# A change to a kernel

A Trainium2 kernel in raw Bass for eight cores. Each change is traced through the code before it is run; then its result is given, and at the end why.

## The inputs

From the reference program:

~~~python
kernel_name = 'mk_macaron_d2_jaxref_r4_f19e78'
~~~

The reference program's inputs, by name, type and shape, before any split over the cores:

~~~text
L0_attn_x: float32 [2, 2048, 256]
L0_attn_q_w: float32 [256, 256]
L0_attn_k_w: float32 [256, 256]
L0_attn_v_w: float32 [256, 256]
L0_attn_Wq: float32 [16, 16, 16]
L0_attn_Wk: float32 [16, 16, 16]
L0_attn_g_w: float32 [256, 256]
L0_attn_g_b: float32 [256]
L0_attn_base_decay_logits: float32 [16, 16]
L0_attn_out_w: float32 [256, 256]
L0_attn_out_b: float32 [256]
L0_attn_ln_g: float32 [256]
L0_attn_ln_b: float32 [256]
L0_ffn_Win: float32 [256, 64]
L0_ffn_bin_: float32 [64]
L0_ffn_W1: float32 [64, 16]
L0_ffn_b1: float32 [64, 16]
L0_ffn_W2: float32 [64, 16]
L0_ffn_b2: float32 [64]
L0_ffn_Wout: float32 [64, 256]
L0_ffn_bout: float32 [256]
L1_attn_Wq: float32 [256, 256]
L1_attn_Wk: float32 [256, 256]
L1_attn_Wv: float32 [256, 256]
L1_attn_Wo: float32 [256, 256]
L1_attn_bo: float32 [256]
L1_ffn_wqkv: float32 [2, 256, 1536]
L1_ffn_q_scale: float32 [2, 64]
L1_ffn_k_scale: float32 [2, 64]
L1_ffn_wo: float32 [2, 512, 256]
L1_ffn_ln_g: float32 [2, 256]
L1_ffn_ln_b: float32 [2, 256]
L1_ffn_w1: float32 [2, 256, 1364]
L1_ffn_b1: float32 [2, 1364]
L1_ffn_w2: float32 [2, 682, 256]
L1_ffn_b2: float32 [2, 256]
~~~

## The kernel

This version passes the check below. Parts that the changes do not touch are left out, as marked.

~~~python
from contextlib import ExitStack
import numpy as np
import concourse.bass as bass
from concourse import mybir
ACT = mybir.ActivationFunctionType
ALU = mybir.AluOpType
AX_X = mybir.AxisListType.X
F32 = mybir.dt.float32
BF16 = mybir.dt.bfloat16
F32R = mybir.dt.float32r
I32 = mybir.dt.int32
P = 128
NCORES = 8
BATCHES = 2
B, T, D = 1, 2048, 256
NT = B * T // P
WT = T // P
KD = D // P
G = 4
GT = G * P
NG = NT // G
# ... lines 22 to 30 left out
def pipeline(units, unroll, stages, each_step=None):
    def program(eng):
        last_lag = max(lag for lag, _ in stages)
        for n in range(units + last_lag):
            for lag, stage in stages:
                if 0 <= n - lag < units:
                    stage(n - lag, (n - lag) % unroll)
            if each_step:
                each_step(n)
    return program
def after_first(n):
    return n > 0
def wait_reuse(eng, sem, unit, depth, per=1):
    if unit >= depth:
        eng.wait_ge(sem, (unit - (depth - 1)) * per)
# ... lines 46 to 49 left out
class Sems:
    phases = 0
    def __init__(self, nc):
        self.nc, self.made = nc, []
        Sems.phases += 1
# ... lines 55 to 58 left out
    def close(self):
        self.nc.clear_and_free_semaphores(self.made)
        self.nc.all_engine_barrier()
class LnBuffers:
    def __init__(self, sb, name, g=G):
        self.g = g
        self.parts = sb(f"{name}_ln_parts", [P, 2, g, 6])
        self.mean_var = sb(f"{name}_ln_mv", [P, 2, g, 2])
        self.var_eps = sb(f"{name}_ln_ve", [P, 2, g])
        self.rstd = sb(f"{name}_ln_rstd", [P, 2, g])
class LnSems:
    def __init__(self, S, name="ln"):
        self.parts, self.mean_var, self.var_eps, self.rstd = (
            S(f"{name}_{x}") for x in ("parts", "mean_var", "var_eps", "rstd"))
def ln_stats(nc, dve, b, s, x, n, p):
    for j in range(b.g):
        at = (n * b.g + j) * D
        nc.vector.bn_stats(b.parts[:, p, j, :], x[:, at:at + D]).then_inc(s.parts, 1)
    dve.wait_ge(s.parts, n * b.g + b.g)
    for j in range(b.g):
        nc.vector.bn_aggr(b.mean_var[:, p, j, :], b.parts[:, p, j, :]).then_inc(s.mean_var, 1)
def ln_scale(nc, pool, b, s, consts, n, p, count=None, g=None):
    g = g or b.g
    pool.wait_ge(s.mean_var, count or n * g + g)
    nc.gpsimd.tensor_tensor(b.var_eps[:, p, 0:g], b.mean_var[:, p, 0:g, 1], consts[:, 1, 0:g], ALU.add).then_inc(s.var_eps, 1)
    pool.wait_ge(s.var_eps, n + 1)
    nc.gpsimd.tensor_tensor(b.rstd[:, p, 0:g], b.var_eps[:, p, 0:g], consts[:, 0, 0:g], ALU.pow).then_inc(s.rstd, 1)
def ln_apply(nc, dve, b, s, x, z, n, p, z_ready, slot=None):
    dve.wait_ge(s.rstd, n + 1)
    for j in range(b.g):
        at = (n * b.g + j) * D
        nc.vector.tensor_scalar(z[:, p if slot is None else slot, j, :], x[:, at:at + D], b.mean_var[:, p, j, 0:1],
                                b.rstd[:, p, j:j + 1], ALU.subtract, ALU.mult).then_inc(z_ready, 1)
class KanWeights:
# ... lines 93 to 109 stand in the diff
        self.bias_high = sb_early("bias_high", [NF, D], F32R)
        self.copies = ((self.win[:, :, 0:NF], w["win"]), (self.win[:, :, NF:P], w["win"]),
                       (self.cols[:, :], w["cols"]), (self.wout[0:NF, :], w["wout"]), (self.wout[NF:P, :], w["wout"]),
                       (self.bout[:, :], w["bout"].to_broadcast([NF, D])))
    def load(self, eng, loaded):
        for to, src in self.copies:
            eng.dma_start(to, src).then_inc(loaded, 16)
def token_wise_kan(nc, x, ident, kan, consts, arrived=None, loaded=None, inner=None, prefetch=None):
    NF, HID, ON_PE = kan.NF, kan.HID, kan.ON_PE
# ... lines 119 to 140 stand in the diff
        def first_use(n):
            return loaded is not None and n == 0
        with nc.Block() as block:
            @block.sync
            def _(sp):
                if prefetch:
                    prefetch(sp)
            @block.gpsimd
            def _(pool):
                if enter:
                    enter.clear()
                if loaded is not None:
# ... lines 153 to 159 stand in the diff
                def prepare(n, p):
# ... lines 161 to 166 stand in the diff
                                            ALU.mult).then_inc(rows_ready, 1)
                    dve.wait_ge(arrived[NG], 16)
                    for i in range(ON_PE):
                        nc.vector.tensor_scalar(kan.diagonal[:, i, :], ident[:, :], w2c[:, i:i + 1], None,
                                                ALU.mult).then_inc(diagonal_ready, 1)
                def out_bias(n, p):
                    if not first_use(n):
                        return
                    dve.wait_ge(bias_summed, 1)
                    nc.vector.tensor_tensor(kan.bias_row[:, :], ps_o[0:NF, 1, 0:D], kan.bout[:, :], ALU.add).then_inc(bias_made, 1)
                    dve.wait_ge(bias_high, 3)
# ... lines 178 to 188 stand in the diff
                            dve.wait_ge(g_begun, n + 1)
                        else:
# ... lines 191 to 196 stand in the diff
                        xs = x[:, ds(n * (G * D) + j * 2 * D, 2 * D)]
                        nc.vector.scalar_tensor_tensor(xs, ps_o[:, j, :], 0.5, xs, ALU.mult,
                                                       ALU.add).then_inc(x_done, 1)
# ... lines 200 to 218 stand in the diff
                            act.wait_ge(col_ready, 1)
                        act.wait_ge(s_done, n + 1)
                        for i in range(first, last):
                            if i < ON_PE:
                                wait_reuse(act, g_begun, n, 1)
                            else:
                                if after_first(n):
                                    act.wait_ge(g_step, (n - 1) * STEPS + i - ON_PE + 1)
                            nc.scalar.activation(h[:, i, :], ps_s[:, p, :], ACT.Relu, bias=kan.bias[:, i:i + 1],
                                                 scale=w1c[:, i:i + 1]).then_inc(relu_done, 1)
                    return stage
                def cut_bias(n, p):
                    if not first_use(n):
                        return
                    act.wait_ge(bias_made, 1)
                    act.wait_ge(cleared, 3)
# ... lines 235 to 248 stand in the diff
                            last = nc.tensor.transpose(ps_t[:, k, j * P:(j + 1) * P],
                                                       z[:, p, j, k * P:(k + 1) * P], ident[:, :])
                    last.then_inc(z_turned, 1)
                def sum_bias(n, p):
# ... lines 253 to 268 stand in the diff
                    if n >= 2:
                        pe.wait_ge(g_step, (n - 2) * STEPS + 1)
                    for i in range(ON_PE):
                        pe.wait_ge(relu_done, n * HID + i + 1)
                        last = nc.tensor.matmul(ps_g[:, p, :], kan.diagonal[:, i, :], h[:, i, :],
                                                start=(i == 0), stop=(i == ON_PE - 1))
                    last.then_inc(g_begun, 1)
                def outwards(n, p):
# ... lines 277 to 291 stand in the diff
        S.close()
class MemoryWeights:
    LOADS = 9
    def __init__(self, nc, c, w, ident):
        sb = lambda name, shape, dt=F32: c.enter_context(nc.sbuf_tensor("mem_" + name, shape, dt))
        self.rope = w["rope"]
        self.proj = sb("proj", [P, KD, 4, D])
        self.rank = sb("rank", [P, 8, P])
        self.cols = sb("cols", [P, 4 + 2 * B])
        self.ident = ident
        self.own = sb("own", [P, 32])
        self.causal = sb("causal", [P, P], I32)
        self.out_w = sb("out_w", [P, 2, D])
        self.rows = sb("rows", [P, 3, D])
        self.copies = [(self.proj[:, :, :, :], w["proj"]), (self.rank[:, :, :], w["rank"]), (self.cols[:, :], w["cols"]),
                       (self.own[:, :], w["own"]), (self.causal[:, :], w["causal"]), (self.out_w[:, :, :], w["out_w"])] + [
                       (self.rows[:, i, :], w[name].to_broadcast([P, D])) for i, name in enumerate(("out_b", "ln_g", "ln_b"))]
    def load(self, eng, loaded):
        for to, src in self.copies:
            eng.dma_start(to, src).then_inc(loaded, 16)
CL, SL = 32, 8
CT, TILES, STATES = P // CL, T // P, 16
DECAY_MIN = 1e-8
def decay_memory(nc, x, ident, consts, w, loaded, W):
    DH = 16
    with ExitStack() as c:
        sb = lambda name, shape, dt=F32: c.enter_context(nc.sbuf_tensor("mem_" + name, shape, dt))
# ... lines 319 to 322 left out
        z = sb("z", [P, NG, G, D])
# ... lines 324 to 331 left out
        with ExitStack() as c2:
            sb2 = lambda name, shape, dt=F32: c2.enter_context(nc.sbuf_tensor("mem_" + name, shape, dt))
            ps = lambda name, n: c2.enter_context(nc.psum_tensor("mem_" + name, [P, n, 512], F32))
            rank, cols = w.rank, w.cols
            proj_cut = [sb2(f"proj_{part}", [P, KD, 4, D], F32R) for part in ("high", "low")]
            rope = sb2("rope", [P, 2, 2, GT])
            ln = LnBuffers(sb2, "mem")
            zT = [sb2(f"zT_{part}", [P, 2, KD, GT], F32R) for part in ("high", "low")]
# ... lines 340 to 342 left out
            ps_t, ps_q, ps_r, ps_v, = ps("pt", KD), ps("pq", 2), ps("pr", 2), ps("pv", 2)
# ... lines 344 to 348 left out
            stats = LnSems(S)
            z_ready, z_turned, zT_high, zT_low = S("z_ready"), S("z_turned"), S("zT_high"), S("zT_low")
            qk_done, roped, rank_done, rank_out = S("qk_done"), S("roped"), S("rank_done"), S("rank_out")
            gv_done, gate_ready, v_copied = S("gv_done"), S("gate_ready"), S("v_copied")
            with nc.Block() as block:
                @block.sync
                def _(sp):
                    def load_rope(n, p):
                        wait_reuse(sp, roped, n, 2, 8)
                        at = n % (NG // B)
                        sp.dma_start(rope[:, p, :, :], w.rope[:, :, ds(at * GT, GT)]).then_inc(rope_in[p], 16)
# ... lines 360 to 362 left out
                def _(pool):
                    def add_biases(n, p):
                        row = lambda i: w.rows[:, i, :].unsqueeze(1).to_broadcast([P, G, D])
                        pool.wait_ge(z_ready, n * G + G)
                        xs = x[:, n * G * D:(n + 1) * G * D].rearrange("p (g d) -> p g d", d=D)
                        nc.gpsimd.tensor_tensor(xs, xs, row(2), ALU.add).then_inc(x_biased, 1)
                        pool.wait_ge(z_turned, n + 1)
# ... lines 370 to 377 left out
                    def tables(n, p):
# ... lines 379 to 386 left out
                        for e in range(2):
                            for i in range(SL):
                                src = powers[:, :, i - half] if i >= half else inverse[:, :, half - 1 - i]
                                nc.gpsimd.tensor_scalar(tq[:, :, e, i], src, cols[:, 2 + 2 * B + e:3 + 2 * B + e], None,
                                                        ALU.mult).then_inc(tables_step, 1)
                    pool.wait_ge(loaded, 16 * w.LOADS)
# ... lines 393 to 397 left out
                def _(act):
                    act.wait_ge(loaded, 16 * w.LOADS)
                    for k in range(KD):
                        nc.scalar.activation(proj_cut[0][:, k, :, :], w.proj[:, k, :, :], ACT.Identity).then_inc(proj_high, 1)
                    nc.scalar.activation(decay[:, :], cols[:, 2:2 + 2 * B], ACT.Sigmoid).then_inc(decay_a, 1)
                    def turned(n, p):
                        wait_reuse(act, gv_done, n, 2, 4)
                        act.wait_ge(z_turned, n + 1)
                        for k in range(KD):
                            nc.scalar.activation(zT[0][:, p, k, :], ps_t[:, k, :], ACT.Identity).then_inc(zT_high, 1)
                    def gates(n, p):
                        for hf in range(2):
                            act.wait_ge(gv_done, n * 4 + hf + 1)
                            wait_reuse(act, rank_out, n, 1, 4)
                            nc.scalar.activation(gate[:, hf, :], ps_v[:, hf, :], ACT.Sigmoid,
                                                 bias=cols[:, hf:hf + 1]).then_inc(gate_ready, 1)
                        for i in range(2):
                            act.wait_ge(gv_done, n * 4 + i + 3)
                            nc.scalar.activation(v_tok[:, n * G + 2 * i:n * G + 2 * i + 2, :].rearrange("p t d -> p (t d)"),
                                                 ps_v[:, i, :], ACT.Identity).then_inc(v_copied, 1)
                    pipeline(NG, 2, [(2, turned), (3, gates)])(act)
                @block.vector
                def _(dve):
                    def normalise(n, p):
                        ln_apply(nc, dve, ln, stats, x, z, n, p, z_ready, n)
                    def cut_proj(n, p):
                        for k in range(KD if n == 0 else 0):
                            dve.wait_ge(proj_high, k + 1)
                            nc.vector.tensor_tensor(proj_cut[1][:, k, :, :], w.proj[:, k, :, :], proj_cut[0][:, k, :, :],
                                                    ALU.subtract).then_inc(proj_low, 1)
                    def cut_z(n, p):
                        for k in range(KD):
                            dve.wait_ge(zT_high, n * KD + k + 1)
                            nc.vector.tensor_tensor(zT[1][:, p, k, :], ps_t[:, k, :], zT[0][:, p, k, :],
                                                    ALU.subtract).then_inc(zT_low, 1)
                    def turn_qk(m):
                        def stage(n, p):
# ... lines 435 to 438 left out
                            for cs in range(2):
                                nc.vector.tensor_tensor(qc[:, m, cs, :], ps_q[:, m % 2, :], rope[:, p, cs, :],
                                                        ALU.mult).then_inc(roped, 1)
                        return stage
                    def ranks(m):
                        def stage(n, p):
# ... lines 445 to 449 left out
                            else:
                                dve.wait_ge(gate_ready, n * 2 + 2)
                                nc.vector.scalar_tensor_tensor(k_g[:, ds(n * GT + hf * B * T, GT)], ps_r[:, m % 2, :],
                                                               DH ** -0.5, gate[:, hf, :], ALU.mult,
                                                               ALU.mult).then_inc(rank_out, 1)
# ... lines 455 to 531 left out
def turn_group(nc, ps_t, z, ident, p, g=G):
# ... lines 533 to 536 left out
def memory_scan(nc, W, q_r, k_g, v_tok, tables, zeroed, w, y):
# ... lines 538 to 540 left out
    with ExitStack() as c:
        sb = lambda name, shape, dt=F32: c.enter_context(nc.sbuf_tensor("scan_" + name, shape, dt))
# ... lines 543 to 547 left out
        ps_a = [c.enter_context(nc.psum_tensor(f"scan_pa{g}", [P, HALVES, 2, P], F32)) for g in range(4)]
        ps_t = c.enter_context(nc.psum_tensor("scan_pt", [P, 512], F32))
        ps_u = c.enter_context(nc.psum_tensor("scan_pu", [P, 512], F32))
        ps_y = c.enter_context(nc.psum_tensor("scan_py", [P, 2, 512], F32))
        S = Sems(nc)
        q_ready, k_ready, qh_ready, v_ready, vb_ready = (S(x) for x in ("q_ready", "k_ready", "qh_ready", "v_ready", "vb_ready"))
        turned, kT_ready, a_done, a_out, u_done, u_ready = (
# ... lines 555 to 558 left out
        with nc.Block() as block:
# ... lines 560 to 564 left out
            def _(pool):
# ... lines 566 to 583 left out
                def part_v(n, p):
                    for e in range(2):
                        cols = lambda a: a.rearrange("p (g e d) -> p g e d", e=2, d=16)[:, :, e, :]
# ... lines 587 to 646 left out
            def _(pe):
# ... lines 648 to 675 left out
                def outputs(n, p):
# ... lines 677 to 683 left out
                    for h in range(HALVES):
# ... lines 685 to 689 left out
                        for ch in range(CT):
                            for g in range(4):
                                rows = slice(32 * g, 32 * g + 32)
                                cols = slice(h * P + ch * CL, h * P + (ch + 1) * CL)
# ... lines 694 to 699 left out
def memory_out(nc, x, consts, y, z, w):
    g, BANKS = 2, 4
    ng = NT // g
    with ExitStack() as c:
        sb = lambda name, shape, dt=F32: c.enter_context(nc.sbuf_tensor("mo_" + name, shape, dt))
        ln = LnBuffers(sb, "mo", g)
        hres = sb("hres", [P, 3, g * D])
        t2 = sb("t2", [P, 2, g, D])
        ps_o = c.enter_context(nc.psum_tensor("mo_po", [P, BANKS, g * D], F32))
        S = Sems(nc)
        out_done, h_done, t2_done, x_done = (S(name) for name in ("out_done", "h_done", "t2_done", "x_done"))
        s = LnSems(S)
        with nc.Block() as block:
# ... lines 713 to 727 left out
            def _(dve):
# ... lines 729 to 734 left out
                def stats(n, p):
# ... lines 736 to 759 left out
IN = HL * DL
MT = 6
# ... lines 762 to 764 left out
class Groups:
    def __init__(self, size):
        self.size = size
        self.before = [sum(size[:n]) for n in range(len(size) + 1)]
        self.halves = [(many + 1) // 2 for many in size]
        self.halves_before = [sum(self.halves[:n]) for n in range(len(size) + 1)]
        self.of_tile = [n for n, many in enumerate(size) for _ in range(many)]
def local_transformer(nc, x, inner, ident, consts, w, W, masks, nt, skip, sizes, store, stored, again):
    groups = Groups(sizes)
    with ExitStack() as c:
        late = c.enter_context(nc.sbuf_tensor(f"late_{Sems.phases}", [P, (nt - skip) * P], F32))
# ... lines 776 to 787 left out
class LateNorm:
    def __init__(self, nc, sb, S, inner, late, shifted, consts, first, groups):
        self.nc, self.inner, self.late, self.shifted, self.consts = nc, inner, late, shifted, consts
        self.first, self.groups = first, groups
        g = max(groups.size)
        self.parts = sb("parts", [P, 2, g, 12])
        self.ln = LnBuffers(sb, "mlp", g)
        self.s = LnSems(S)
    def sides(self, n, j):
        tile = self.groups.before[n] + j
        at = tile_at(self.first + tile)
        return self.inner[:, at:at + P], self.late[:, tile * P:(tile + 1) * P]
    def stats(self, dve, n, p):
# ... lines 801 to 810 left out
class EnterInner:
    def __init__(self, nc, sb, S, x, inner, consts, g):
        self.nc, self.x, self.inner, self.consts, self.g = nc, x, inner, consts, g
        self.ln = LnBuffers(sb, "in", g)
        self.minus_mean = sb("in_minus_mean", [P, 2, g])
        self.shift = sb("in_shift", [P, 2, g])
        self.s = LnSems(S, "in_ln")
        self.neg_done, self.shift_ready, self.z_done = S("in_neg_done"), S("in_shift_ready"), S("in_z_done")
    def clear(self):
        self.nc.gpsimd.memset(self.inner[:, 0:D], 0.0)
    def stats(self, dve, n, p):
        wait_reuse(dve, self.shift_ready, n, 2)
        ln_stats(self.nc, dve, self.ln, self.s, self.x, n, p)
    def scale(self, pool, n, p):
        nc, ln, g = self.nc, self.ln, self.g
# ... lines 826 to 841 left out
    own, before = n % 3, (n - 1) % 3
    return min(own, before), max(own, before), 2 if n == 0 else 0 if own < before else 1
class WeightLoad:
    COLS, RING = 512, 3
    def __init__(self, nc, S, stage, tag, matrices, steps):
        self.nc, self.stage, self.pieces = nc, stage, []
        for high, low, src in matrices:
            for a in range(0, src.shape[1], self.COLS):
                b = a + self.COLS
                self.pieces.append((high[:, a:b], low[:, a:b], src[:, a:b]))
        self.per_step = -(-len(self.pieces) // steps)
        self.arrived = [S(f"{tag}_in{i}") for i in range(self.RING)]
        self.high_ready, self.low_ready = S(f"{tag}_high"), S(f"{tag}_low")
# ... lines 855 to 861 left out
    def high(self, act, n):
        for i, r, high, _, _ in self.of_step(n):
            act.wait_ge(self.arrived[r], i // self.RING * 16 + 16)
            self.nc.scalar.activation(high, self.stage[:, r, :], ACT.Identity).then_inc(self.high_ready, 1)
    def low(self, dve, n):
        for i, r, high, low, _ in self.of_step(n):
# ... lines 868 to 870 left out
        for i, r, high, low, _ in self.of_step(n):
# ... lines 872 to 875 left out
class LocalWeights:
    def __init__(self, nc, c, w):
        self.nc, self.c, self.w = nc, c, w
    def two(self, name, cols):
        return [self.c.enter_context(self.nc.sbuf_tensor(f"lw_{name}_{part}", [P, cols], F32R, side="right"))
                for part in ("high", "low")]
    def place_attention(self):
        self.stage = self.c.enter_context(
            self.nc.sbuf_tensor("lw_stage", [P, WeightLoad.RING, WeightLoad.COLS], F32, side="right"))
# ... lines 885 to 895 left out
def window_attention(nc, inner, ident, consts, w, W, layer, masks, first, nt, skip, late, shifted, groups, norm):
# ... lines 897 to 900 left out
    with ExitStack() as c:
        sb = lambda name, shape, dt=F32: c.enter_context(nc.sbuf_tensor(tag + name, shape, dt))
# ... lines 903 to 906 left out
        hT = [sb(f"hT_{part}", [P, 4, KD, P + 4], F32R) for part in ("high", "low")]
# ... lines 908 to 914 left out
        turned = sb("turned", [P, 2, IN])
        qk = sb("qk", [P, 2, 2, IN])
        v = sb("v", [P, 4, IN])
        qT = [sb(f"qT_{part}", [P, 4, P], F32R) for part in ("high", "low")]
        kT = [sb(f"kT_{part}", [P, 4, 3, P], F32R) for part in ("high", "low")]
# ... lines 920 to 925 left out
        oT = [sb(f"oT_{part}", [P, 4, P], F32R) for part in ("high", "low")]
        ps = lambda name: c.enter_context(nc.psum_tensor(tag + name, [P, 512], F32))
        ps_qk = [ps("ps_q"), ps("ps_k")]
        ps_s = [ps("ps_s0"), ps("ps_s1")]
        ps_p = [ps("ps_p0"), ps("ps_p1")]
        ps_hv = ps("ps_hv")
        ps_o = ps("ps_o")
        S = Sems(nc)
        load = W.mlp(S, layer, nt - 1)
        table_arrived = [S(f"table_in{i}") for i in range(3)]
        loaded, cleared, table_ready = S("loaded"), S("cleared"), S("table_ready")
# ... lines 937 to 942 left out
        s_done, max_done, nmx_ready, exp_done = S("s_done"), S("max_done"), S("nmx_ready"), S("exp_done")
# ... lines 944 to 953 left out
        with nc.Block() as block:
# ... lines 955 to 1069 left out
            def _(dve):
# ... lines 1071 to 1111 left out
                def cut_qk(n, u):
                    for i, part in enumerate((qT, kT)):
                        high, low = (a[:, :, :] if i == 0 else a[:, :, n % 3, :] for a in part)
# ... lines 1115 to 1146 left out
                def residual(n, u):
# ... lines 1148 to 1157 left out
            def _(pe):
# ... lines 1159 to 1192 left out
                def scores(half):
                    def stage(n, u):
# ... lines 1195 to 1200 left out
                        low, high, _ = key_slots(n)
# ... lines 1202 to 1223 left out
                def weigh(*js):
                    def stage(n, u):
# ... lines 1226 to 1228 left out
                        low, high, _ = key_slots(n)
# ... lines 1230 to 1255 left out
PARTS_OF = ((0, 0), (0, 1), (1, 0))
def add_products(nc, out, pairs):
    for i, (lhs, rhs) in enumerate(pairs):
        last = nc.tensor.matmul(out, lhs, rhs, start=(i == 0), stop=(i == len(pairs) - 1))
    return last
def gated_mlp(nc, inner, ident, consts, w, W, layer, following, first, groups, late, norm, finish):
# ... lines 1262 to 1264 left out
    HID = 682
    LAST, A_ROW = HID - (MT - 1) * P, P // 2
    RING = MT + MT // 2
    tag = f"gm{Sems.phases}_"
    with ExitStack() as c:
        sb = lambda name, shape, dt=F32: c.enter_context(nc.sbuf_tensor(tag + name, shape, dt))
        ps = lambda name, n: c.enter_context(nc.psum_tensor(tag + "ps_" + name, [P, n, 512], F32))
        w1 = [part[:, :].rearrange("p (k m) -> p k m", k=KD) for part in W.w1]
        w2 = W.w2
        cols = sb("cols", [P, 2 * KD + 2 * MT])
        z = sb("z", [P, 2, g, D])
        zT = sb("zT", [P, KD, gt])
        zT_cut = [sb(f"zT_{part}", [P, 2, KD, gt], F32R) for part in ("high", "low")]
# ... lines 1278 to 1280 left out
        u_cut = [sb(f"u_{part}", [P, RING, gt], F32R) for part in ("high", "low")]
        ps_t, ps_g, ps_a, ps_o = ps("t", KD), ps("g", 2), ps("a", 2), ps("o", half)
        S = Sems(nc)
# ... lines 1284 to 1287 left out
        z_ready, z_turned, zT_ready = S("z_ready"), S("z_turned"), S("zT_ready")
        g_done, a_done, gelu_ready, u_ready = S("g_done"), S("a_done"), S("gelu_ready"), S("u_ready")
        out_done, inner_done = S("out_done"), S("inner_done")
        ring = lambda n, m: (n * MT + m) % RING
        u_slot = lambda m: m % 3 if m < MT - 1 else 3
        at = lambda n, j: tile_at(first + groups.before[n] + j)
        with nc.Block() as block:
# ... lines 1295 to 1314 left out
            def _(dve):
                dve.wait_ge(ones_set, 1)
                def cut_z(n, p):
                    for k in range(KD):
                        dve.wait_ge(z_high, n * KD + k + 1)
                        nc.vector.tensor_tensor(zT_cut[1][:, p, k, 0:width(n)], zT[:, k, 0:width(n)], zT_cut[0][:, p, k, 0:width(n)],
                                                ALU.subtract).then_inc(z_low, 1)
                def stats(n, p):
                    if n:
                        norm.stats(dve, n, p)
                def normalise(n, p):
                    wait_reuse(dve, z_turned, n, 2)
                    dve.wait_ge(norm.s.rstd, n + 1)
                    for j in range(groups.size[n]):
                        for i, side in enumerate(norm.sides(n, j)):
                            nc.vector.tensor_scalar(z[:, p, j, i * P:i * P + P], side,
                                                    norm.ln.mean_var[:, p, j, 0:1], norm.ln.rstd[:, p, j:j + 1],
                                                    ALU.subtract, ALU.mult).then_inc(z_ready, 1)
# ... lines 1333 to 1356 left out
                def residual(n, p):
# ... lines 1358 to 1372 left out
            def _(act):
                act.wait_ge(cols_in, 16)
                nc.scalar.activation(gelu_table[:, :], consts[:, 0, 0:1], ACT.Gelu)
                def turned(n, p):
# ... lines 1377 to 1441 left out
CUTS = 2
# ... lines 1443 to 1445 left out
class FullWeights:
    def __init__(self, nc, c):
        self.wo = c.enter_context(nc.sbuf_tensor("full_wo", [P, KD, D], F32))
        self.bo = c.enter_context(nc.sbuf_tensor("full_bo", [P, D], F32))
def attention_inputs(nc, x, x_own, ident, consts, w, q_parts, k_parts, v_all, x_dram, x_stored, own, full, wo_in):
# ... lines 1451 to 1453 left out
    before = [sum(tiles[:u]) for u in range(units + 1)]
# ... lines 1455 to 1458 left out
    with ExitStack() as c:
        sb = lambda name, shape, dt=F32: c.enter_context(nc.sbuf_tensor("ai_" + name, shape, dt))
        ps = lambda name, n: c.enter_context(nc.psum_tensor("ai_ps_" + name, [P, n, 512], F32))
        wp = sb("wp", [P, KD, 3, D])
        ln = LnBuffers(sb, "ai", G)
        z = sb("z", [P, 2, G, D])
        zT = sb("zT", [P, KD, before[units] * P])
        parts = sb("parts", [P, 2, 2, CUTS, GT], F32R)
        ps_t, ps_q, ps_v = ps("t", KD), ps("q", 4), ps("v", 2)
        S = Sems(nc)
        loaded, rows_in, gathered, s = S("loaded"), S("rows_in"), S("gathered"), LnSems(S)
        z_ready, z_turned, zT_ready = S("z_ready"), S("z_turned"), S("zT_ready")
# ... lines 1471 to 1477 left out
        with nc.Block() as block:
# ... lines 1479 to 1509 left out
            def _(act):
                def turned(u, p):
# ... lines 1512 to 1533 left out
            def _(dve):
                def statistics(u, p):
# ... lines 1536 to 1542 left out
                def normalise(u, p):
                    wait_reuse(dve, z_turned, u, 2)
                    dve.wait_ge(s.rstd, u + 1)
                    for j in range(tiles[u]):
                        nc.vector.tensor_scalar(z[:, p, j, :], source(u, j), ln.mean_var[:, p, j, 0:1],
                                                ln.rstd[:, p, j:j + 1], ALU.subtract, ALU.mult).then_inc(z_ready, 1)
                def cut(u, p):
                    for m in range(2):
                        at = u * 2 + m
                        dve.wait_ge(top_ready, at + 1)
                        top, low = (parts[:, p, m, i, 0:width(u)] for i in range(CUTS))
# ... lines 1554 to 1594 left out
def attention_heads(nc, ident, q_parts, k_parts, v_all, o_all):
    COLS = 512
    KC = T // COLS
    QH = QN // 2
# ... lines 1599 to 1601 left out
    RING = PM * QN // COLS
    EXP_ROWS, MAX_ROWS = slice(0, DEPTH_S + CUTS), slice(UPPER, UPPER + DEPTH_S)
    with ExitStack() as c:
        sb = lambda name, shape, dt=F32: c.enter_context(nc.sbuf_tensor("ah_" + name, shape, dt))
# ... lines 1606 to 1618 left out
        ps_s = [c.enter_context(nc.psum_tensor(f"ah_ps_s{i}", [P, COLS], F32)) for i in range(3)]
        ps_o = c.enter_context(nc.psum_tensor("ah_ps_o", [P, COLS], F32))
        S = Sems(nc)
# ... lines 1622 to 1625 left out
        s_done, p_ready, pv_done, num_ready = (S(y) for y in ("s_done", "p_ready", "pv_done", "num_ready"))
# ... lines 1627 to 1629 left out
        with nc.Block() as block:
# ... lines 1631 to 1699 left out
            def _(dve):
                turned = ps_o[:, 0:QH].rearrange("p (j e c r) -> p j e c r", j=3, e=2, c=2)
# ... lines 1702 to 1725 left out
                def max_low(n, u):
                    dve.wait_ge(m2_high, n + 1)
                    nc.vector.scalar_tensor_tensor(m2[:, :, 1], mtop[:, u, :], -1.0, m2[:, :, 0], ALU.mult,
                                                   ALU.subtract).then_inc(m2_low, 1)
# ... lines 1730 to 1738 left out
            def _(pe):
# ... lines 1740 to 1751 left out
                def for_exp(i):
                    def stage(n, u):
# ... lines 1754 to 1764 left out
                        last.then_inc(s_done, 1)
                    return stage
                def weigh(pair):
# ... lines 1768 to 1798 left out
def attention_out(nc, x, inner, ident, consts, full, wo_in, o_all, keep_first):
    with ExitStack() as c:
        sb = lambda name, shape, dt=F32: c.enter_context(nc.sbuf_tensor("ao_" + name, shape, dt))
        ps = lambda name, n: c.enter_context(nc.psum_tensor("ao_ps_" + name, [P, n, 512], F32))
# ... lines 1803 to 1805 left out
        ps_t, ps_o = ps("t", 2 * KD), ps("o", 2 * B)
        S = Sems(nc)
# ... lines 1808 to 1810 left out
        o_turned, oT_ready, out_done, out_ready, x_done = (
            S(y) for y in ("o_turned", "oT_ready", "out_done", "out_ready", "x_done"))
        with nc.Block() as block:
# ... lines 1814 to 1821 left out
            def _(pe):
# ... lines 1823 to 1831 left out
                def project(n, p):
                    pe.wait_ge(oT_ready, n * KD + KD)
                    wait_reuse(pe, out_ready, n, 2, B)
                    for b in range(B):
                        for t in range(2):
                            at = (t * B + b) * P
                            for k in range(KD):
                                last = nc.tensor.matmul(ps_o[:, p * B + b, t * D:(t + 1) * D], oT[:, p, k, at:at + P],
                                                        wo[:, k, :], start=(k == 0), stop=(k == KD - 1))
                        last.then_inc(out_done, 1)
                pipeline((QT // 2), 2, [(1, project), (0, turn)])(pe)
            @block.scalar
            def _(act):
                def turned(n, p):
                    wait_reuse(act, out_done, n, 2, B)
                    act.wait_ge(o_turned, n + 1)
                    for k in range(KD):
                        nc.scalar.activation(oT[:, p, k, :], ps_t[:, p * KD + k, 0:2 * P], ACT.Identity).then_inc(oT_ready, 1)
                pipeline((QT // 2), 2, [(0, turned), (1, lambda n, p: enter.apply(act, n, p))])(act)
            @block.vector
            def _(dve):
                dve.wait_ge(wo_in, 32)
                def add(n, p):
                    for b in range(B):
                        dve.wait_ge(out_done, n * B + b + 1)
                        wait_reuse(dve, x_done, n, 2, B)
                        nc.vector.tensor_tensor(out[:, p * B + b, :].rearrange("p (t d) -> p t d", t=2),
                                                ps_o[:, p * B + b, :].rearrange("p (t d) -> p t d", t=2),
# ... lines 1860 to 1865 left out
                def enter_stats(n, p):
                    dve.wait_ge(x_done, n * B + B)
                    enter.stats(dve, n, p)
                pipeline(QT // 2, 2, [(0, add), (0, enter_stats)])(dve)
                first = inner[:, tile_at(0):tile_at(0) + D]
                dve.wait_ge(keep_in, 16)
                dve.wait_ge(enter.z_done, 1)
                nc.vector.tensor_scalar(first, first, keep[:, :], None, ALU.mult)
        S.close()
def build(nc, ins, out):
    Sems.phases = 0
    x_stored, out_stored = nc.alloc_semaphore("x_stored"), nc.alloc_semaphore("out_stored")
    with ExitStack() as c:
        rows_own = c.enter_context(nc.sbuf_tensor("rows_own", [P, QT], I32))
        ident = c.enter_context(nc.sbuf_tensor("identity", [P, P], F32))
        consts = c.enter_context(nc.sbuf_tensor("consts", [P, 3, 16], F32))
        x = c.enter_context(nc.sbuf_tensor("x_tiles", [P, NT * D], F32))
        rows = lambda dram: dram.rearrange("(n p) d -> p n d", p=P)
        of = lambda prefix: {k[2:]: v for k, v in ins.items() if k.startswith(prefix)}
        x_dram = nc.dram_tensor("x_before_attention", [T, D], F32).ap()
# ... lines 1886 to 1893 stand in the diff
        memory_loaded = S_memory("memory_loaded")
        with nc.Block() as block:
            @block.sync
            def _(sp):
                for n in range(NG):
                    sp.dma_start(x[:, n * G * D:(n + 1) * G * D].rearrange("p (n d) -> p n d", d=D),
                                 rows(ins["x"])[:, n * G:(n + 1) * G, :]).then_inc(arrived[n], 16)
                    if n == 0:
                        sp.dma_start(ident[:, :], ins["ident"]).then_inc(arrived[NG], 16)
            @block.scalar
            def _(act):
                kan.load(act, kan_loaded)
            @block.gpsimd
            def _(pool):
                nc.gpsimd.memset(consts[:, 0, :], -0.5)
                nc.gpsimd.memset(consts[:, 1, :], EPS)
                nc.gpsimd.memset(consts[:, 2, :], -1.0)
# ... lines 1911 to 1916 stand in the diff
        c_memory.close()
        W.place_mlp()
        inner = c.enter_context(nc.sbuf_tensor("inner", [P, (NT + 1) * D], F32))
        token_wise_kan(nc, x, ident, kan, consts, None, None, inner)
        local_transformer(nc, x, inner, ident, consts, {**of("l_"), "table": ins["l_table_all"]}, W,
                          [ins["l_mask"]] * 2, NT, 0, [LG] * (NT // LG), rows(x_dram), x_stored, True)
        x_own = c.enter_context(nc.sbuf_tensor("x_own", [P, QT * D], F32))
        with ExitStack() as c_full:
            o_all = c_full.enter_context(nc.sbuf_tensor("o_all", [P, QT * D], F32))
            v_all = c_full.enter_context(nc.sbuf_tensor("v_all", [P, NU * WT * DF], F32))
            full = FullWeights(nc, c_full)
            S_full = Sems(nc)
            wo_in = S_full("wo_in")
            attention_inputs(nc, x, x_own, ident, consts, of("f_"), q_parts, k_parts, v_all, x_dram, x_stored,
                             (rows_own, ins["rows_own"]), full, wo_in)
            attention_heads(nc, ident, q_parts, k_parts, v_all, o_all)
            attention_out(nc, x_own, inner, ident, consts, full, wo_in, o_all, ins["keep_first"])
            S_full.close()
        local_transformer(nc, x_own, inner, ident, consts, {**of("l_"), "table": ins["l_table_own"]}, W,
                          [ins["l_mask_own"], ins["l_mask"]], QT, HALO_TILES, OWN_GROUPS, rows(out), out_stored, False)
def by_block(w, k=P):
    return np.ascontiguousarray(w.reshape(-1, k, w.shape[-1]).transpose(1, 0, 2))
def kan_arrays(Win, bin_, W1, b1, W2, b2, Wout, bout):
    halves = lambda a: np.ascontiguousarray(a.reshape(64, 2, 8).transpose(1, 0, 2).reshape(P, 8))
    twice = lambda a: np.concatenate([a, a])[:, None]
    cols = np.concatenate([twice(bin_), twice(b2), halves(W1), halves(b1), halves(W2)], 1)
    return {"k_win": by_block(Win), "k_cols": cols, "k_wout": Wout, "k_bout": bout[None, :]}
def memory_arrays(q_w, k_w, v_w, Wq, Wk, g_w, g_b, base_decay_logits, out_w, out_b, ln_g, ln_b):
    proj = np.stack([by_block(a.T) for a in (q_w, k_w, v_w, g_w)], 2)
    rank = np.zeros((P, 8, P), np.float32)
    for m, (w, hf) in enumerate(((Wq, 0), (Wq, 1), (Wk, 0), (Wk, 1))):
# ... lines 1948 to 1954 left out
    cols = np.concatenate([halves(g_b), np.repeat(halves(base_decay_logits.reshape(-1)), B, 1), parity], 1)
    own = (row[:, None] // 16 % 2 == np.arange(32)[None, :] // 16).astype(np.float32)
    causal = ((row[:, None] // CL == row[None, :] // CL) & (row[:, None] <= row[None, :])).astype(np.int32)
    return {"m_proj": proj, "m_rank": rank, "m_cols": cols, "m_rope": rope_table(), "m_own": own, "m_causal": causal,
# ... lines 1959 to 1966 left out
def local_arrays(wqkv, q_scale, k_scale, wo, ln_g, ln_b, w1, b1, w2, b2):
# ... lines 1968 to 1971 left out
    last = 5 * P
# ... lines 1973 to 1980 left out
    cols = np.zeros((2, P, 4 + 12), np.float32)
# ... lines 1982 to 2010 left out
    own, before = np.where(j <= i, 0, far), np.where(j >= i, 0, far)
# ... lines 2012 to 2037 left out
def kernel(**inputs):
# ... lines 2039 to 2047 left out
    for name, a in own.items():
        ins[name] = nc.dram_tensor(f"in_{name}_dram", a.shape, mybir.dt.from_np(a.dtype), kind="ExternalInput").ap()
# ... lines 2050 to 2055 left out
~~~

## The check

Each version is built for the chip and then run in the instruction-level simulator with its race detector on. The run must end, and the outputs must be finite and agree with the reference within bounds. A version can fail by a data race, a semaphore race, a deadlock, NaN or inf, wrong values, a read of memory that it has not written, or a refusal by the build. The simulator fills memory that was never written with NaN and refuses most reads of bytes that still belong to an earlier tile.

## Change 1, to the kernel above

~~~diff
--- before.py
+++ after.py
@@ -93,17 +93,23 @@
     NF, HID = 64, 8
     ON_PE = 3
     LOADS = 6
-    def __init__(self, nc, c, c_early, w):
+    def __init__(self, nc, c, w):
+        self.nc, self.w = nc, w
         sb = lambda name, shape, dt=F32: c.enter_context(nc.sbuf_tensor("kan_" + name, shape, dt))
-        sb_early = lambda name, shape, dt=F32: c_early.enter_context(nc.sbuf_tensor("kan_" + name, shape, dt))
         NF, HID = self.NF, self.HID
-        self.win = sb("win", [P, KD, P])
-        self.wout = sb("wout", [P, D])
+        self.win_cut = [sb(f"win_{part}", [P, KD, P], F32R) for part in ("high", "low")]
+        self.wout_cut = [sb(f"wout_{part}", [P, D], F32R) for part in ("high", "low")]
         self.cols = sb("cols", [P, 2 + 3 * HID])
         self.bias = sb("bias", [P, HID])
         self.diagonal = sb("diagonal", [P, self.ON_PE, P])
         self.out_bias = sb("out_bias", [NF, 2, D], F32R)
         self.ones = sb("ones", [NF, P], F32R)
+    def place_early(self, c_early):
+        nc, w = self.nc, self.w
+        sb_early = lambda name, shape, dt=F32: c_early.enter_context(nc.sbuf_tensor("kan_" + name, shape, dt))
+        NF = self.NF
+        self.win = sb_early("win", [P, KD, P])
+        self.wout = sb_early("wout", [P, D])
         self.b2_rows = sb_early("b2_rows", [NF, P])
         self.bout = sb_early("bout", [NF, D])
         self.bias_row = sb_early("bias_row", [NF, D])
@@ -119,22 +125,25 @@
     with ExitStack() as c:
         sb = lambda name, shape, dt=F32: c.enter_context(nc.sbuf_tensor(f"ff{Sems.phases}_{name}", shape, dt))
         ps = lambda name, n: c.enter_context(nc.psum_tensor(f"ff{Sems.phases}_{name}", [P, n, 512], F32))
-        win, wout, cols = kan.win, kan.wout, kan.cols
+        win, wout, cols = kan.win_cut, kan.wout_cut, kan.cols
         b_in, b_2 = cols[:, 0:1], cols[:, 1:2]
         w1c, b1c, w2c = (cols[:, 2 + HID * i:2 + HID * (i + 1)] for i in range(3))
         ln = LnBuffers(sb, "k")
         z = sb("kan_z", [P, 2, G, D])
-        zT = sb("kan_zT", [P, 2, KD, GT])
+        zT = [sb(f"kan_zT_{part}", [P, 2, KD, GT], F32R) for part in ("high", "low")]
         h = sb("kan_h", [P, HID, GT])
         g = sb("kan_g", [P, 2, GT])
+        g_cut = [sb(f"kan_g_{part}", [P, 2, GT], F32R) for part in ("high", "low")]
         ps_t, ps_s, ps_g, ps_o = ps("kan_pt", KD), ps("kan_ps", 2), ps("kan_pg", 2), ps("kan_po", 2)
         S = Sems(nc)
         rows_ready, bias_summed, bias_made, bias_high, bias_ready = (
             S("rows_ready"), S("bias_summed"), S("bias_made"), S("bias_high"), S("bias_ready"))
         cleared, col_ready, diagonal_ready = S("cleared"), S("col_ready"), S("diagonal_ready")
         stats = LnSems(S)
-        z_ready, z_turned, zT_ready = S("z_ready"), S("z_turned"), S("zT_ready")
+        weights_high, weights_low = S("weights_high"), S("weights_low")
+        z_ready, z_turned, zT_high, zT_low = S("z_ready"), S("z_turned"), S("zT_high"), S("zT_low")
         s_done, relu_done, g_begun, g_step = S("s_done"), S("relu_done"), S("g_begun"), S("g_step")
+        g_high, g_low = S("g_high"), S("g_low")
         out_done, x_done = S("out_done"), S("x_done")
         enter = EnterInner(nc, sb, S, x, inner, consts, G) if inner is not None else None
         STEPS = HID - ON_PE
@@ -153,7 +162,14 @@
                     nc.gpsimd.memset(kan.out_bias[:, :, :].bitcast(F32), 0.0).then_inc(cleared, 1)
                     nc.gpsimd.memset(kan.ones[:, :].bitcast(F32), 1.0).then_inc(cleared, 1)
                     nc.gpsimd.memset(kan.b2_rows[:, :], 1.0).then_inc(cleared, 1)
-                pipeline(NG, 2, [(0, lambda n, p: ln_scale(nc, pool, ln, stats, consts, n, p))] +
+                def normalise(n, p):
+                    wait_reuse(pool, z_turned, n, 2)
+                    pool.wait_ge(stats.rstd, n + 1)
+                    for j in range(G):
+                        at = (n * G + j) * D
+                        nc.gpsimd.tensor_scalar(z[:, p, j, :], x[:, at:at + D], ln.mean_var[:, p, j, 0:1],
+                                                ln.rstd[:, p, j:j + 1], ALU.subtract, ALU.mult).then_inc(z_ready, 1)
+                pipeline(NG, 2, [(0, lambda n, p: ln_scale(nc, pool, ln, stats, consts, n, p)), (0, normalise)] +
                          ([(6, lambda n, p: enter.scale(pool, n, p))] if enter else []))(pool)
             @block.vector
             def _(dve):
@@ -161,6 +177,9 @@
                     if not first_use(n):
                         return
                     dve.wait_ge(loaded, 16 * kan.LOADS)
+                    dve.wait_ge(weights_high, 2)
+                    nc.vector.tensor_tensor(win[1][:, :, :], kan.win[:, :, :], win[0][:, :, :], ALU.subtract).then_inc(weights_low, 1)
+                    nc.vector.tensor_tensor(wout[1][:, :], kan.wout[:, :], wout[0][:, :], ALU.subtract).then_inc(weights_low, 1)
                     nc.vector.scalar_tensor_tensor(kan.bias[:, :], w1c, b_in, b1c, ALU.mult, ALU.add).then_inc(col_ready, 1)
                     dve.wait_ge(cleared, 3)
                     nc.vector.tensor_scalar(kan.b2_rows[:, :], kan.b2_rows[:, :], cols[0:NF, 1:2], None,
@@ -178,11 +197,13 @@
                     for i in range(2):
                         nc.vector.tensor_tensor(kan.out_bias[32:33, i, :], kan.bias_row[32:33, :], kan.bias_high[32:33, :],
                                                 ALU.subtract).then_inc(bias_ready, 1)
-                def normalise(n, p):
-                    wait_reuse(dve, z_turned, n, 2)
-                    ln_apply(nc, dve, ln, stats, x, z, n, p, z_ready)
+                def cut_z(n, p):
+                    for k in range(KD):
+                        dve.wait_ge(zT_high, n * KD + k + 1)
+                        nc.vector.tensor_tensor(zT[1][:, p, k, :], ps_t[:, k, :], zT[0][:, p, k, :], ALU.subtract).then_inc(zT_low, 1)
                 def weigh(n, p):
-                    wait_reuse(dve, out_done, n, 2, 2)
+                    if n >= 2:
+                        dve.wait_ge(g_high, n - 1)
                     for i in range(STEPS):
                         dve.wait_ge(relu_done, n * HID + ON_PE + i + 1)
                         if i == 0:
@@ -191,6 +212,9 @@
                             dve.wait_ge(g_step, n * STEPS + i)
                         nc.vector.scalar_tensor_tensor(g[:, p, :], h[:, ON_PE + i, :], w2c[:, ON_PE + i:ON_PE + i + 1],
                                                        g[:, p, :] if i else ps_g[:, p, :], ALU.mult, ALU.add).then_inc(g_step, 1)
+                def cut_g(n, p):
+                    dve.wait_ge(g_high, n + 1)
+                    nc.vector.tensor_tensor(g_cut[1][:, p, :], g[:, p, :], g_cut[0][:, p, :], ALU.subtract).then_inc(g_low, 1)
                 def residual(n, p):
                     for j in range(2):
                         dve.wait_ge(out_done, n * 2 + j + 1)
@@ -200,19 +224,30 @@
                 def statistics(n, p):
                     if arrived:
                         dve.wait_ge(arrived[n], 16)
+                    wait_reuse(dve, z_ready, n, 2, G)
                     ln_stats(nc, dve, ln, stats, x, n, p)
                 def enter_stats(n, p):
                     dve.wait_ge(x_done, n * 2 + 2)
                     enter.stats(dve, n, p)
-                pipeline(NG, 2, [(0, statistics), (0, prepare), (1, normalise), (2, out_bias), (3, weigh), (4, residual)] +
+                pipeline(NG, 2, [(0, statistics), (0, prepare), (2, cut_z), (2, out_bias), (3, weigh), (4, residual), (3, cut_g)] +
                          ([(5, enter_stats)] if enter else []))(dve)
             @block.scalar
             def _(act):
+                def cut_weights(n, p):
+                    if not first_use(n):
+                        return
+                    act.wait_ge(loaded, 16 * kan.LOADS)
+                    nc.scalar.activation(win[0][:, :, :], kan.win[:, :, :], ACT.Identity).then_inc(weights_high, 1)
+                    nc.scalar.activation(wout[0][:, :], kan.wout[:, :], ACT.Identity).then_inc(weights_high, 1)
                 def turned(n, p):
                     wait_reuse(act, s_done, n, 2)
                     act.wait_ge(z_turned, n + 1)
                     for k in range(KD):
-                        nc.scalar.activation(zT[:, p, k, :], ps_t[:, k, :], ACT.Identity).then_inc(zT_ready, 1)
+                        nc.scalar.activation(zT[0][:, p, k, :], ps_t[:, k, :], ACT.Identity).then_inc(zT_high, 1)
+                def high_g(n, p):
+                    wait_reuse(act, out_done, n, 2, 2)
+                    act.wait_ge(g_step, n * STEPS + STEPS)
+                    nc.scalar.activation(g_cut[0][:, p, :], g[:, p, :], ACT.Identity).then_inc(g_high, 1)
                 def relus(first, last):
                     def stage(n, p):
                         if first_use(n):
@@ -235,14 +270,14 @@
                     for i in range(2):
                         nc.scalar.activation(kan.out_bias[0:1, i, :], kan.bias_row[0:1, :], ACT.Identity).then_inc(bias_high, 1)
                     nc.scalar.activation(kan.bias_high[32:33, :], kan.bias_row[32:33, :], ACT.Identity).then_inc(bias_high, 1)
-                pipeline(NG, 2, [(2, turned), (3, relus(0, HID)), (2, cut_bias)] +
+                pipeline(NG, 2, [(0, cut_weights), (2, turned), (3, relus(0, HID)), (3, high_g), (2, cut_bias)] +
                          ([(7, lambda n, p: enter.apply(act, n, p))] if enter else []))(act)
             @block.tensor
             def _(pe):
                 if arrived:
                     pe.wait_ge(arrived[NG], 16)
                 def turn(n, p):
-                    wait_reuse(pe, zT_ready, n, 1, KD)
+                    wait_reuse(pe, zT_low, n, 1, KD)
                     pe.wait_ge(z_ready, n * G + G)
                     for j in range(G):
                         for k in range(KD):
@@ -253,16 +288,14 @@
                     if not first_use(n):
                         return
                     pe.wait_ge(rows_ready, 1)
-                    nc.tensor.matmul(ps_o[:, 1, 0:D], kan.b2_rows[:, :], wout[0:NF, :], start=True, stop=True).then_inc(bias_summed, 1)
+                    nc.tensor.matmul(ps_o[:, 1, 0:D], kan.b2_rows[:, :], kan.wout[0:NF, :], start=True, stop=True).then_inc(bias_summed, 1)
                 def project(n, p):
                     if first_use(n):
-                        pe.wait_ge(loaded, 16 * kan.LOADS)
+                        pe.wait_ge(weights_low, 2)
                     wait_reuse(pe, relu_done, n, 2, HID)
-                    pe.wait_ge(zT_ready, n * KD + KD)
-                    for k in range(KD):
-                        last = nc.tensor.matmul(ps_s[:, p, :], win[:, k, :], zT[:, p, k, :],
-                                                start=(k == 0), stop=(k == KD - 1))
-                    last.then_inc(s_done, 1)
+                    pe.wait_ge(zT_low, n * KD + KD)
+                    add_products(nc, ps_s[:, p, :], [(win[i][:, k, :], zT[j][:, p, k, :])
+                                                     for k in range(KD) for i, j in PARTS_OF]).then_inc(s_done, 1)
                 def begin(n, p):
                     if first_use(n):
                         pe.wait_ge(diagonal_ready, ON_PE)
@@ -277,15 +310,17 @@
                     if first_use(n):
                         pe.wait_ge(bias_ready, 2)
                         pe.wait_ge(bias_high, 3)
-                    pe.wait_ge(g_step, n * STEPS + STEPS)
+                    pe.wait_ge(g_low, n + 1)
                     for j in range(G):
                         if j % 2 == 0:
                             if after_first(n):
                                 pe.wait_ge(x_done, (n - 1) * 2 + j // 2 + 1)
                             nc.tensor.matmul(ps_o[:, j // 2, :], kan.ones[:, :], kan.out_bias[:, :, :].rearrange("p i d -> p (i d)"),
                                              start=True, stop=False)
-                        last = nc.tensor.matmul(ps_o[:, j // 2, (j % 2) * D:(j % 2 + 1) * D],
-                                                g[:, p, j * P:(j + 1) * P], wout[:, :], start=False, stop=(j % 2 == 1))
+                        for i, (a, b) in enumerate(PARTS_OF):
+                            last = nc.tensor.matmul(ps_o[:, j // 2, (j % 2) * D:(j % 2 + 1) * D],
+                                                    g_cut[a][:, p, j * P:(j + 1) * P], wout[b][:, :], start=False,
+                                                    stop=(j % 2 == 1 and i == 2))
                         if j % 2 == 1:
                             last.then_inc(out_done, 1)
                 pipeline(NG, 2, [(1, sum_bias), (1, turn), (2, project), (3, begin), (4, outwards)])(pe)
@@ -1886,8 +1921,10 @@
         q_parts = nc.dram_tensor("q_parts", [NU, CUTS, DF, QN], F32).ap()
         k_parts = nc.dram_tensor("k_parts", [NU, CUTS, DF, T], F32).ap()
         c_memory = c.enter_context(ExitStack())
-        kan = KanWeights(nc, c, c_memory, of("k_"))
+        kan = KanWeights(nc, c, of("k_"))
         memory = MemoryWeights(nc, c_memory, of("m_"), ident)
+        c_early = c.enter_context(ExitStack())
+        kan.place_early(c_early)
         S_memory, S = Sems(nc), Sems(nc)
         arrived = [S(f"x_in{n}") for n in range(NG)] + [S("ident_in")]
         kan_loaded = S("kan_loaded")
@@ -1911,6 +1948,7 @@
         token_wise_kan(nc, x, ident, kan, consts, arrived, kan_loaded,
                        prefetch=lambda sp: memory.load(sp, memory_loaded))
         S.close()
+        c_early.close()
         W = LocalWeights(nc, c, of("l_"))
         decay_memory(nc, x, ident, consts, memory, memory_loaded, W)
         S_memory.close()
~~~

### Trace

1. The hunks, in order:
- KanWeights: `win_cut` and `wout_cut` (F32R high/low) become persistent. The raw `win` and `wout` move to `place_early`, with `b2_rows`, `bout`, `bias_row`, `bias_high` and the `copies` tuple.
- `token_wise_kan` buffers: `zT` becomes a high/low pair and `g_cut` is new. Semaphores `weights_high/low`, `zT_high/low` and `g_high/low` replace `zT_ready`.
- Pool gains `normalise`, and DVE loses it. DVE gains the weight lows, `cut_z` and `cut_g`, and `weigh` waits on `g_high`.
- `statistics` gains a `z_ready` wait.
- ACT gains `cut_weights` and `high_g`, and `turned` writes `zT[0]`.
- PE: `turn` and `project` wait on `zT_low`, `outwards` on `g_low`, and products use PARTS_OF.
- build: `c_early` opens after the memory weights and closes before `LocalWeights`.

2. Lifetimes. Do `copies` and the second call see valid names? The unprinted-in-hunk lines `self.copies = (...)` follow `bias_high`, so they now sit in `place_early`, where `w` and `NF` are set and `self.cols` already exists. `place_early` runs before `kan.load`. The count is 2+1+2+1 = 6 = LOADS. The second call has `loaded=None`, so `first_use` is false and raw `kan.win`/`kan.wout` are never read. It reads `win_cut`/`wout_cut`, held by `c`. Their bytes were written in call one.

3. Is the stack order kept? Allocation runs kan (c), memory (c_memory), early, then the ff buffers. The ff buffers close first, then early, then later memory. `token_wise_kan` ends in `S.close()` with `all_engine_barrier`, so `decay_memory` may reuse the early bytes. The prefetch DMAs still in flight target memory tensors, which stay allocated.

4. Space. `zT` grows 8192 B and `g_cut` adds 8192 B. The persistent part grows 2048+2048-1024-1024 = 2048 B. Call one holds x 16 KiB, z 8, zT 16, h 16, g 4, g_cut 8, memory weights about 18 and early about 6, far under 208 KiB. Later phases carry these persistent 2048 B; their totals cannot be formed from the printed lines. PSUM stays at 2+2+2+2 = 8 banks.

5. Weights cut. ACT waits `loaded` 96 and writes `win[0]` and `wout[0]`. DVE waits `loaded` and `weights_high` 2, then writes the lows. PE waits `weights_low` 2 in `project(0)`, which implies the highs. `outwards` is later in the PE stream. `sum_bias` reads raw `kan.wout` after `rows_ready`, which DVE raises after its `loaded` wait. Closed.

6. Pool `normalise(n)`: does it read unfinished statistics? `ln_scale` on Pool waits `mean_var` n*4+4, and `normalise` waits `stats.rstd` n+1, so the Pool-to-Pool read has the semaphore the Trainium skill (GPSIMD Engine Reference) asks for between Q7 cores. x of group n has arrived, since DVE waited `arrived[n]` before bn_stats, and `mean_var` carries that. All operands are fp32 SBUF, with no PSUM, so they are legal on Pool.

7. Buffer reuse in LN. Does `statistics(2)` overwrite slot 0 under the Pool's read? It waits `z_ready` >= (2-1)*4 = 4, all four tiles of unit 0. For n=3 it waits 8. `rstd[p]` is rewritten only after `mean_var` of n, which follows that wait. `z[:, p]` is guarded by `z_turned` >= n-1. Residual writes x group n after `out_done` for n, which descends from `z_ready`, `z_turned`, zT, s and relus. That orders Pool's reads of x before DVE's write.

8. `ps_t` and zT. ACT reads bank k and raises `zT_high`; DVE `cut_z` waits n*2+k+1 and then reads bank k while ACT may read bank k+1. The banks differ, as `ps_t` has one bank per k. PE `turn(n)` waits `zT_low` >= n*2, after both readers. `zT[0][p]` at n=2 waits `s_done` >= 1, which covers PE's reads, and DVE's read through `zT_low`. `zT[1][p]` inherits this through `zT_high`.

9. The removed `out_done` wait in `weigh`. PE no longer reads `g`; the readers besides `weigh` itself are ACT `high_g` and DVE `cut_g`. `weigh(2)` waits `g_high` >= 1, covering `high_g(0)`. Is `cut_g(0)` done? `weigh(2)` at i=0 also waits `g_begun` 3, raised by `begin(2)` at PE step 5. PE passed `g_low` >= 1 in `outwards(0)` at step 4, so `cut_g(0)` has completed. The same holds at `weigh(3)`: `outwards(1)` and `begin(3)` are at steps 5 and 6, in that order.

10. `g_cut`. `high_g(2)` waits `out_done` >= 2, the end of unit 0's products, and `out_done` implies `g_low` 1, so `cut_g(0)` no longer reads `g_cut[0]`. `cut_g(2)` waits `g_high` 3, which follows the same wait, so `g_cut[1][0]` is free. RAW: `high_g(n)` waits `g_step` 5n+5; `cut_g(n)` waits `g_high` n+1, which implies `g_step`.

11. Deadlock, first trips. Step 0: DVE `prepare` waits `weights_high` 2; ACT step 0 needs only `loaded`. Step 2: DVE `statistics(2)` waits `z_ready` 4, and Pool unit 0 needs only `mean_var` 4. `cut_z(0)` waits ACT `turned(0)`, which waits PE `turn(0)` at step 1. `out_bias(0)` raises `bias_made` before waiting `bias_high`; ACT reaches `cut_bias(0)` after `turned(0)` only. PE `turn(1)` waits `zT_low` 2, raised by `cut_z(0)`. No cycle.

12. Step 3: DVE runs `statistics(3)` (needs `z_ready` 8 from Pool unit 1), `cut_z(1)`, `weigh(0)`, `cut_g(0)`. ACT runs `turned(1)`, `relus(0)`, `high_g(0)`. PE runs `turn(2)` (needs `zT_low` 4 from `cut_z(1)`, ahead of `weigh(0)`), `project(1)`, `begin(0)`. Pool `normalise(2)` needs `z_turned` 1. `high_g(0)` needs `g_step` 5, and `weigh(0)` needs relus and `g_begun` 1. All come in order.

13. Step 4: residual(0) stands before `cut_g(1)` on DVE. It waits `outwards(0)`, which follows `turn(3)`, `project(2)`, `begin(1)` on PE. `begin(1)` needs `relus(1)`, which needs `g_begun` 1 and `g_step` up to 5. `outwards(0)` needs `g_low` 1 from step 3. Free. Last: step 6 has `weigh(3)`, residual(2), `cut_g(3)`; step 7 residual(3) needs `g_low` 4. `enter_stats` and `enter.scale` keep their lags; ACT `apply` begins at step 7, after `high_g(3)` at step 6.

14. PE arithmetic. Project: six products with start only at the first. Outwards: the bias matmul starts the full bank [128, 512], then 3 products per 256-column half accumulate with start=False; stop falls at j odd, i=2. The missing term is low times low, which is tiny. Operands are all F32R, written as F32R by ACT or DVE, with the same layouts as `proj_cut`. `z_ready` comes from Pool alone and `zT_low` from DVE alone, so no wait has mixed increments.

15. Forecast. No fault emerges. The riskiest new access is `weigh(n)` rewriting `g[:, p, :]` after the loss of its `out_done` wait; `dve.wait_ge(g_high, n - 1)` with the `g_begun` wait behind `outwards` closes it. What remains is later-phase space, which the printed lines do not settle. A pass is expected.

Verdict before the run: it passes the check (chance of passing: 87 in 100).

### Result

The version passed the check. It also gave the right result on a Trainium2 chip.

## Why change 1 passed

A near version failed with a data race:

~~~text
RaceCondition: Single-core race (core 0)
WRITE(ff2_k_ln_mv) without proper synchronization with prior op READ(ff2_k_ln_mv) which is Pool instruction #12, but this WRITE is only synchronized with Pool instructions through #10.
Prior Instruction I-102 :  PL TensorTensor wait:S[ln_mean_var_3]>=4 out=[dt.float32@ff2_k_ln_ve_set:[[8, 128], [1, 4]]] in=[dt.float32@ff2_k_ln_mv_set+1:[[16, 128], [2, 4]], dt.float32@consts_set+16:[[48, 128], [1, 4]]] op=AluOpType.add  update:S[ln_var_eps_3]++1
Current Instruction I-178 : DVE BNStatsAggregate wait:S[ln_parts_3]>=12 out=[dt.float32@ff2_k_ln_mv_set:[[16, 128], [1, 2]]] in=[dt.float32@ff2_k_ln_parts_set:[[48, 128], [1, 6]]]  update:S[ln_mean_var_3]++1
~~~

From that version to this one:

~~~diff
--- before.py
+++ after.py
@@ -225,4 +225,5 @@
                     if arrived:
                         dve.wait_ge(arrived[n], 16)
+                    wait_reuse(dve, z_ready, n, 2, G)
                     ln_stats(nc, dve, ln, stats, x, n, p)
                 def enter_stats(n, p):
~~~

The riskiest move is `normalise` going from DVE to Pool. `mean_var` has two slots. `statistics(2)` writes slot 0 again through `bn_aggr`, while Pool reads it for unit 0 in `ln_scale` and `normalise`.

In the passing kernel DVE itself ran `ln_apply`. Its `dve.wait_ge(s.rstd, n + 1)` held at step 1, before `statistics(2)` at step 2, and its own reads of slot 0 came before the `bn_stats` of unit 2, whose `s.parts` count DVE waits for ahead of `bn_aggr`. The move takes that wait off DVE.

`wait_reuse(dve, z_ready, n, 2, G)` replaces it: `z_ready` 4 before unit 2 and 8 before unit 3. Pool raises it from the four `tensor_scalar` instructions of each unit, and those wait for `rstd`, so both kinds of Pool read are covered.

The near version lacks only this line. Its message pairs I-178, the unit 2 `BNStatsAggregate` (`ln_parts_3` >= 12), with I-102, the unit 0 `TensorTensor` (`ln_mean_var_3` >= 4) that reads `ff2_k_ln_mv`. DVE was synchronised with Pool only through #10, and the read is #12.

The deciding rule is that a slot's writer must wait for its readers on another engine. The message shows it, and the Trainium skill's architecture overview says that engines synchronise only through semaphores.

The trace in hindsight. The forecast was right. Step 7 decided it: it asked whether `statistics(2)` overwrites slot 0 under Pool's read and closed it with `z_ready` 4, then 8 for unit 3. Those counts recount correctly, and the near run shows that very pair.

Step 14 is false in "Operands are all F32R, written as F32R by ACT or DVE": `kan.ones`, an operand of the bias matmul in `outwards`, is written by Pool's `memset` through `bitcast(F32)`, and `out_bias` is first cleared that way too.

The result settles the doubt that steps 4 and 15 left open, whether later phases have room; their totals rested on left-out lines.

To carry over. When a stage that reads a double-buffered statistic moves to another engine, check that the engine rewriting the slot still waits for the moved reads, since its old wait left with the stage.
